# A change to a kernel

A Trainium2 kernel in raw Bass. Each change is traced through the code before it is run; then its result is given, and at the end why.

## The inputs

From the reference program:

~~~python
kernel_name = 'mk_vit_tower_cls_d1_tok_img4096_r4_869221'
~~~

The reference program's inputs, by name, type and shape:

~~~text
x: float32 [32, 128, 64, 2]
cls_tok: float32 [1, 1, 1024]
L0_tok_log_dt: float32 [128]
L0_tok_B: float32 [128, 64, 2]
L0_tok_inv_A_real: float32 [128, 64]
L0_tok_A_imag: float32 [128, 64]
L0_attn_Wq: float32 [1024, 1024]
L0_attn_Wk: float32 [256, 1024]
L0_attn_Wv: float32 [256, 1024]
L0_attn_Wo: float32 [1024, 1024]
L0_ffn_w: float32 [1024, 1024]
L0_ffn_b: float32 [1024]
~~~

## The kernel

This version passes the check below. Parts that the changes do not touch are left out, as marked.

~~~python
from contextlib import ExitStack
from dataclasses import dataclass
import math
from typing import Any
import numpy as np
import concourse.bass as bass
from concourse import mybir
F32 = mybir.dt.float32
F32R = mybir.dt.float32r
BF16 = mybir.dt.bfloat16
I32 = mybir.dt.int32
ALU = mybir.AluOpType
ACT = mybir.ActivationFunctionType
AX = mybir.AxisListType
P = 128
NB = 32
NH = 128
NS = 64
L = 1024
JB = 8
PB = L // JB
HEADS, HKV, DH = 32, 8, 32
GQ = HEADS // HKV
HALVES = HEADS // 16
EC = L // P
KV = HKV * DH
QKV = L + 2 * KV
NBLK = QKV // 512
BK = 512
# ... lines 30 to 73 left out
def number(tile):
    return 2 * tile[0] + tile[1]
def nth(tile):
    return number(tile) + 1
def fixed(tile):
    return isinstance(tile[0], int)
def at(tile, n):
    return fixed(tile) and number(tile) == n
def exists(tile, count):
    return not fixed(tile) or 0 <= number(tile) < count
def has_rows(tile):
    return not fixed(tile) or -1 <= number(tile) < NB
def last_rows(tile):
    return at(tile, -1)
def at_least(eng, sem, value):
    if isinstance(value, int) and value <= 0:
        return
    eng.wait_ge(sem, value)
# ... lines 92 to 177 left out
def mix_stage(nc, ctx, x, log_dt, B, inv_A, A_im, consts, h_dram, sbuf, psum, cst, ident_b, half_c, less_magic, magic,
# ... lines 179 to 181 left out
    def sem(name):
        return ctx.enter_context(nc.semaphore("mix_" + name))
# ... lines 184 to 257 left out
    def gpsimd(pool):
# ... lines 259 to 276 left out
        nc.gpsimd.tensor_tensor(den[:], den[:], te[:], ALU.add).then_inc(den_ready, 1)
# ... lines 278 to 287 left out
    def tensor(pe, between):
# ... lines 289 to 296 left out
        for kind, i in TURNS:
            if kind == "g":
# ... lines 299 to 304 left out
                for q in range(4):
                    part, slot = divmod(4 * i + q, JB)
                    mm = nc.tensor.transpose(g_ps[:, part, slot, :],
                                             dup[:, 4 * i + q].rearrange("h n r -> h (n r)"), ident)
                mm.then_inc(turned, 1)
# ... lines 310 to 320 left out
            if kind == "swap":
                hs = NH // XR
                mm = nc.tensor.matmul(bank[:], swap, c1[:, i * hs:(i + 1) * hs, :].rearrange("p h c -> p (h c)"),
                                      start=True, stop=True)
            elif kind == "x":
                for q in range(4):
                    mm = nc.tensor.transpose(bank[:, q * P:(q + 1) * P],
                                             xin[:, 4 * i + q].rearrange("h n r -> h (n r)"), ident)
            else:
                for q, slot in enumerate((S_DECAY, S_TURN)):
                    mm = nc.tensor.transpose(bank[:, q * P:(q + 1) * P],
                                             dup[:, slot].rearrange("h n r -> h (n r)"), ident)
            mm.then_inc(turned, 1)
        for k in range(NCP):
            pe.wait_ge(powers_ready, k + 1)
            for half in range(2):
                if k > 0:
                    pe.wait_ge(products, 2 * k + half + 1)
                for i in range(PAIRS):
# ... lines 340 to 345 left out
                    for e in range(2):
                        for jj in range(2):
                            h = 2 * i + e
                            slots = slice(jj * (JB // 2), (jj + 1) * (JB // 2))
                            cols = slice((2 * e + jj) * PB, (2 * e + jj + 1) * PB)
                            for term in (m1, m2):
                                mm = nc.tensor.matmul(bank[:, cols],
# ... lines 353 to 355 left out
                    mm.then_inc(rows_ready, 1)
                    if (k, half) == (NCP - 1, 1):
                        between(i)
    def scalar(act, between, load_last_rows):
        def copy_round(r):
# ... lines 361 to 363 left out
            if kind == "x":
                nc.scalar.copy(c1[:, :, 4 * i:4 * i + 4].rearrange("p h c -> p c h"),
                               bank[:].rearrange("p (c h) -> p c h", c=4)).then_inc(turned_out, 1)
            elif kind == "swap":
                hs = NH // XR
                nc.scalar.copy(c2[:, i * hs:(i + 1) * hs, :].rearrange("p h c -> p (h c)"),
                               bank[:]).then_inc(turned_out, 1)
            else:
                nc.scalar.copy(rates[:], bank[:, 0:2 * P].rearrange("p (q h) -> p q h", q=2)).then_inc(turned_out, 1)
        def magnitudes(k, h0, n):
            if h0 == 0:
                at_least(act, rows_ready, 2 * PAIRS * (k - 2))
# ... lines 376 to 380 left out
        def sine(k):
            act.wait_ge(fracs, k + 1)
            at_least(act, powers_ready, k)
# ... lines 384 to 406 left out
        for k in range(NCP):
            for half in range(2):
                if k >= 1:
                    act.wait_ge(rows_stored[half], 16 * JB // 2 * k)
                for i in range(PAIRS):
                    act.wait_ge(rows_ready, unit(k, half, i + 1))
                    nc.scalar.copy(ho[:, half, 2 * i:2 * i + 2, :],
# ... lines 414 to 422 left out
    def vector(v):
# ... lines 424 to 428 left out
        V = nc.vector
# ... lines 430 to 433 left out
        def whole(k):
            v.wait_ge(phases, k + 1)
            at_least(v, fracs, k)
            V.tensor_scalar(kb[:], yb[:, k % 2], MAGIC, -MAGIC, ALU.add, ALU.add).then_inc(wholes, 1)
# ... lines 438 to 442 left out
        link(V.tensor_scalar(tb[:], di[:], 1.0 / (2.0 * math.pi), MAGIC, ALU.mult, ALU.add))
        link(V.tensor_scalar(tb[:], tb[:], -MAGIC, None, ALU.add))
        link(V.scalar_tensor_tensor(ta[:], tb[:], -6.28125, di[:], ALU.mult, ALU.add))
        link(V.scalar_tensor_tensor(ta[:], tb[:], -(2.0 * math.pi - 6.28125), ta[:], ALU.mult, ALU.add))
# ... lines 447 to 452 left out
        for slot in range(1, JB):
            V.tensor_scalar(wj[:, 0, slot - 1, :], turn[:], float(PB * block_of(slot)), 0.25, ALU.mult, ALU.add)
            last = V.tensor_scalar(wj[:, 1, slot - 1, :], turn[:], float(PB * block_of(slot)), None, ALU.mult)
        link(last)
        link(V.tensor_scalar(wk[:], wj[:], MAGIC, -MAGIC, ALU.add, ALU.add))
# ... lines 458 to 460 left out
        for f in (720.0, 120.0, 24.0, 6.0, 2.0, 1.0):
            link(V.scalar_tensor_tensor(em[:], em[:], 1.0 / f, tb[:], ALU.add, ALU.mult))
        for _ in range(6):
            link(V.scalar_tensor_tensor(em[:], em[:], 2.0, em[:], ALU.add, ALU.mult))
# ... lines 465 to 467 left out
        link(V.tensor_scalar(tc[:], tb[:], -1.0, 1.0, ALU.mult, ALU.add))
        link(V.tensor_tensor(tc[:], tc[:], em[:], ALU.mult))
        link(V.tensor_tensor(tc[:], tc[:], tb[:], ALU.subtract))
        link(V.scalar_tensor_tensor(tb[:], em[:], 1.0, s1[:], ALU.add, ALU.mult))
        v.wait_ge(den_ready, 1)
        link(V.reciprocal(den[:], den[:]))
# ... lines 474 to 478 left out
        link(V.tensor_tensor(s2[:], s2[:], tc[:], ALU.add))
        V.scalar_tensor_tensor(s1[:], s1[:], 2.0, den[:], ALU.mult, ALU.mult)
        link(V.scalar_tensor_tensor(s2[:], s2[:], -2.0, den[:], ALU.mult, ALU.mult))
        def times(re, im, t, ar, ai, br, bi, between=lambda: None):
# ... lines 483 to 488 left out
            link(V.tensor_tensor(im, im, t, ALU.add))
        v.wait_ge(phases, 1)
        V.tensor_scalar(kb[:], yb[:, 0], MAGIC, -MAGIC, ALU.add, ALU.add).then_inc(wholes, 1)
# ... lines 492 to 508 left out
        def coefficients(k, half):
            at_least(v, rows_ready, unit(k - 1, half, PAIRS))
# ... lines 511 to 529 left out
        for half in range(2):
# ... lines 531 to 535 left out
        V.tensor_copy(ident_b[:], ident).then_inc(products, 2)
# ... lines 537 to 544 left out
def attention_stage(nc, ctx, cls, h_dram, p_dram, ctx_dram, tail_dram, ml_dram, v0_dram, scale_dram, sbuf, psum, small_sb, cst,
                    ident_b, half_c, less_magic, magic, h_stored, products, rows_out, powers_ready, raw_in, load_w, shared):
    XROUNDS = EC * P // BK
# ... lines 548 to 550 left out
    def sem(name):
        return ctx.enter_context(nc.semaphore("att_" + name))
# ... lines 553 to 556 left out
    cls_sb, w_raw, wq, wq8 = sbuf["cls_sb"], sbuf["w_raw"], sbuf["wq"], sbuf["wq8"]
# ... lines 558 to 563 left out
    ps = [psum[f"att_ps{i}"] for i in range(8)]
    S_BANK = ps[0:4]
    C_BANK = ps[4]
    Y_BANK = ps[5]
# ... lines 568 to 613 left out
    inverse_ready = sem("inverse_ready")
# ... lines 615 to 635 left out
    def x_bank(n, r):
        return C_BANK if r == 1 else Y_BANK
# ... lines 638 to 672 left out
    def load_last_rows(eng, rows, parts):
        eng.wait_ge(rows_out, 8 * NCP)
        for j in parts:
            cols = L // GQ
            eng.dma_start(hbuf[0:NB, 1, j * cols:(j + 1) * cols], rows[NB * j:NB * j + NB]).then_inc(h_end_in, 16)
# ... lines 678 to 682 left out
    def sync(sp, load_ahead):
        def store(b, half):
            sp.wait_ge(ctx_ready, 2 * number(b) + half + 1)
            sp.dma_start(ctx_dram[bass.ds(number(b), 1), :, half * BK:(half + 1) * BK]
# ... lines 687 to 697 left out
        def turn_w(u):
            sp.wait_ge(quantised, u + 1)
            sp.dma_start(wq8[:, :, u * P:(u + 1) * P], wq[:, u % 2, :], transpose=True).then_inc(w_turned[u % 2], 16)
# ... lines 701 to 719 left out
        def body(t):
            c = shifted(t, -2)
            if exists(shifted(t, 2), NB) and fixed(t) and number(t) <= 0:
# ... lines 723 to 765 left out
        for half in range(2):
            sp.wait_ge(h_stored[half], 16 * JB // 2 * NCP)
        iterations(sp, body)
    def gpsimd(pool, lower_ahead):
# ... lines 770 to 773 left out
        def rope_sum(t, blk):
            cols = KV if blk == 0 else BK
# ... lines 776 to 779 left out
            elif blk == 0:
                at_least(pool, k_turned, number(t))
                dst = rsk[:]
            else:
                at_least(pool, q_turned, 2 * number(t) + blk - 1)
                dst = rsq[:]
            G.tensor_tensor(dst, ra[rows, 0:cols], rb[rows, 0:cols], ALU.add
                            ).then_inc(rope_ready, NBLK if last_rows(t) else 1)
        def normalise(n, r):
# ... lines 789 to 791 left out
            cols = slice(r * BK, (r + 1) * BK)
            G.tensor_scalar(xn[:, cols], hbuf[:, n[1], cols], mv[:, 0:1], rstd[:], ALU.subtract, ALU.mult
                            ).then_inc(xn_ready, 1)
        def round_w(u):
            pool.wait_ge(winv_ready, u + 1)
            G.tensor_scalar(w_raw[:, u % 4, :], w_raw[:, u % 4, :], winv[:, u:u + 1], MAGIC, ALU.mult, ALU.add
# ... lines 798 to 800 left out
        def normalise_p(b, g):
            n = STEPS * number(b) + g
            pool.wait_ge(inverse_ready, n + 1)
# ... lines 804 to 814 left out
        def body(t):
# ... lines 816 to 825 left out
            for s in range(STEPS):
                if s == 2 and exists(b, NB):
                    pool.wait_ge(v_stored, nth(b) + 1)
                    if not fixed(b) or number(b) >= 2:
# ... lines 830 to 866 left out
    def pe_round(pe, r):
# ... lines 868 to 879 left out
        bank = ps[r % 4 + (4 if r < R_MIX else 0)]
        for q in range(4):
            src = xn[:, (4 * i + q) * P:(4 * i + q + 1) * P] if kind == "x" else \
                raw[i // EC][:, q, (i % EC) * P:(i % EC + 1) * P]
            mm = nc.tensor.transpose(bank[:, q * P:(q + 1) * P], src, ident)
        mm.then_inc(turned, 1)
    def tensor(pe, turn_wo, project_ahead):
        PARTS = ((xT_hi, w_hi), (xT_hi, w_lo), (xT_lo, w_hi))
        def project(t, n0, n1):
            for n in range(n0, n1):
                blk, r = divmod(n, EC * 3)
                e, part = divmod(r, 3)
                q = NBLK * nth(t) + blk
                bank = PROJ[(t[1] + blk) % 2]
                if r == 0:
                    if not (at(t, 0) and blk == 0):
                        at_least(pe, rot_ready, q - 1)
                    if blk == 2:
                        pe.wait_ge(v_stored, nth(t) + 1)
                    if at(t, 0) and blk == 1:
                        pe.wait_ge(v_stored, 1)
                    if last_rows(t):
                        pe.wait_ge(hi_done, R_MIX + XROUNDS)
                        pe.wait_ge(lo_done, R_MIX + XROUNDS)
                    if at(t, 0) and blk > 0:
                        pe.wait_ge(hi_done, R_ALL - EC * (2 - blk))
                        pe.wait_ge(lo_done, R_ALL - EC * (2 - blk))
                if blk == 0 and r in (0, EC * 3 // 2):
                    half = r // (EC * 3 // 2)
                    pe.wait_ge(x_hi, 2 * nth(t) + half + 1)
                    pe.wait_ge(x_lo, 2 * nth(t) + half + 1)
                x_part, w_part = PARTS[part]
                tok = 0 if blk == 0 and not last_rows(t) else 1
                mm = nc.tensor.matmul(bank[:], x_part[:, t[1], e, tok:tok + P], w_part[blk][:, e, :],
                                      start=(r == 0), stop=(r == EC * 3 - 1))
                if r == EC * 3 - 1:
                    mm.then_inc(projected, NBLK if last_rows(t) else 1)
        def turn_k(t):
            u = number(t)
            pe.wait_ge(rope_ready, NBLK * nth(t) + 1)
            at_least(pe, q_stored, 2 * u)
            pe.wait_ge(x_lo, 2 * nth(t) + 2)
            for a in range(HALVES):
                mm = nc.tensor.transpose(Y_BANK[:, a * P:(a + 1) * P], rsk[:, a * P:(a + 1) * P], ident)
            mm.then_inc(k_turned, 1)
        def turn_q(b, half):
# ... lines 926 to 933 left out
            for q in range(GQ):
                mm = nc.tensor.transpose(Y_BANK[:, q * P:(q + 1) * P], rsq[:, q * P:(q + 1) * P], ident)
            mm.then_inc(q_turned, 1)
        def turn_x(n, r):
            pe.wait_ge(xn_ready, XROUNDS * nth(n) + r + 1)
            at_least(pe, x_lo, 2 * nth(n))
            at_least(pe, k_stored, number(n))
            if r == 1 and exists(shifted(n, -3), NB):
                pe.wait_ge(ctx_ready, 2 * number(shifted(n, -3)) + 1)
            for q in range(4):
                mm = nc.tensor.transpose(x_bank(n, r)[:, q * P:(q + 1) * P],
                                         xn[:, (4 * r + q) * P:(4 * r + q + 1) * P], ident)
            mm.then_inc(x_turned, 1)
        def scores(b, half):
            at_least(pe, masked, STEPS * number(b) + 4 * half)
            pe.wait_ge(q_stored, 2 * number(b) + half + 1)
            pe.wait_ge(k_stored, number(b) + 1)
            for q in range(GQ):
                for j in range(4):
                    rows = slice(DH * j, DH * (j + 1))
                    mm = nc.tensor.matmul(S_BANK[j][:, q * P:(q + 1) * P], qT[rows, half, q, :],
                                          kT[rows, b[1], half, :], start=True, stop=True)
            mm.then_inc(scored, 1)
        def weigh(b, half):
# ... lines 958 to 960 left out
            at_least(pe, ctx_ready, 2 * u + half)
            if half == 1 and exists(shifted(b, 3), NB):
                pe.wait_ge(x_lo, 2 * nth(shifted(b, 3)) + 2)
            for j in range(4):
                g = 4 * half + j
                for q in range(GQ):
                    mm = nc.tensor.matmul(C_BANK[DH * q:DH * (q + 1), j * P:(j + 1) * P],
# ... lines 968 to 970 left out
            mm.then_inc(weighed, 1)
        def body(t):
# ... lines 973 to 976 left out
            for s in range(STEPS):
# ... lines 978 to 981 left out
                if has_rows(t):
                    project(t, min(s * per_step, count), min(s * per_step + ahead, count))
# ... lines 984 to 998 left out
                if has_rows(t):
                    project(t, min(s * per_step + ahead, count), min((s + 1) * per_step, count))
# ... lines 1001 to 1005 left out
    def act_round(act, r):
# ... lines 1007 to 1010 left out
        bank = ps[r % 4 + (4 if r < R_MIX else 0)]
        if kind == "x":
            nc.scalar.copy(xT_hi[:, :, 4 * i:4 * i + 4, 0],
                           bank[:].rearrange("p (c k) -> p c k", c=4)[:, :, 0].unsqueeze(1)
                           .to_broadcast([P, 2, 4])).then_inc(hi_done, 1)
        else:
            nc.scalar.copy(w_hi[i // EC][:, i % EC, :], bank[:]).then_inc(hi_done, 1)
    def scalar(act, copy_wo, upper_ahead, load_wo, load_first):
        def store_k(t):
            act.wait_ge(k_turned, number(t) + 1)
            nc.scalar.copy(kT[:, t[1]], Y_BANK[:, 0:HALVES * P].rearrange("p (a k) -> p a k", a=HALVES)
                           ).then_inc(k_stored, 1)
        def store_q(t, half):
            act.wait_ge(q_turned, 2 * number(t) + half + 1)
            at_least(act, q_saved, 2 * number(t) + half - 1)
            nc.scalar.copy(qT[:, half], Y_BANK[:].rearrange("p (q k) -> p q k", q=GQ)).then_inc(q_stored, 1)
        def exponentials(b, g):
            n = STEPS * number(b) + g
            act.wait_ge(negmax_ready, n + 1)
            at_least(act, p_turned, n - 3)
# ... lines 1031 to 1035 left out
        def split_x(n, r):
            act.wait_ge(x_turned, 2 * nth(n) + r + 1)
            nc.scalar.copy(xT_hi[:, n[1], 4 * r:4 * r + 4, 1:WHOLE],
                           x_bank(n, r)[:].rearrange("p (c k) -> p c k", c=4)).then_inc(x_hi, 1)
        def store_v(t):
            bank = PROJ[t[1]]
            act.wait_ge(rot_ready, NBLK * nth(t) + (NBLK if last_rows(t) else 1))
            if last_rows(t):
                for half in range(2):
                    act.wait_ge(h_stored[half], 16 * JB // 2 * NCP)
                nc.scalar.copy(v_end[0:NB], bank[0:NB, KV:2 * KV]).then_inc(v_stored, 1)
                return
            at_least(act, v_moved, number(t))
            nc.scalar.copy(v_new[:], bank[:, KV:2 * KV]).then_inc(v_stored, 1)
        def context(b, half):
            u = 2 * number(b) + half
            act.wait_ge(weighed, u + 1)
            at_least(act, ctx_stored[half], 16 * number(b))
            at_least(act, ctx_saved, u - 1)
            nc.scalar.copy(ctxo[:, half, :], C_BANK[:]).then_inc(ctx_ready, 1)
        def quantise_w(u):
# ... lines 1057 to 1063 left out
            at_least(act, w_turned[u % 2], 16 * (u // 2))
            nc.scalar.activation(wq[:, u % 2, :], w_raw[:, u % 4, :], ACT.Identity, bias=less_magic[:]
                                 ).then_inc(quantised, 1)
        def body(t):
            b, c, n = shifted(t, -1), shifted(t, -2), shifted(t, 1)
            for s in range(STEPS):
                if s == 0 and exists(shifted(t, 2), NB) and not (fixed(t) and number(t) <= 0):
# ... lines 1071 to 1108 left out
    def vector(v, lower_wo, finish_ahead):
        V = nc.vector
# ... lines 1111 to 1122 left out
        def statistics(n):
# ... lines 1124 to 1129 left out
            for q in range(2):
                V.bn_stats(st[rows, q, :], hbuf[rows, n[1], q * BK:(q + 1) * BK]).then_inc(stats, 1)
# ... lines 1132 to 1135 left out
            V.tensor_scalar(ve[rows], mv[rows, 1:2], 1e-5, None, ALU.add).then_inc(var_ready, 1)
        def normalise_last_rows(n):
# ... lines 1138 to 1140 left out
            for r in range(XROUNDS):
                cols = slice(r * BK, (r + 1) * BK)
                V.tensor_scalar(xn[rows, cols], hbuf[rows, n[1], cols], mv[rows, 0:1], rstd[rows],
# ... lines 1144 to 1150 left out
        def rotate(t, blk):
            n = NBLK * nth(t) + blk
            heads = HKV if blk == 0 else BK // DH
# ... lines 1154 to 1164 left out
            at_least(v, rope_ready, n)
# ... lines 1166 to 1172 left out
        def part_turned(b, g):
            n = STEPS * number(b) + g
            v.wait_ge(p_ready, n + 1)
            at_least(v, p_parted[g % 2], 256 * number(b) + 64 * (g // 2))
# ... lines 1177 to 1181 left out
        def mask(b, g):
            n = STEPS * number(b) + g
            v.wait_ge(scored, 2 * number(b) + g // 4 + 1)
            at_least(v, exp_done, n - 1)
            V.tensor_tensor(sm[:, g % 2], S_BANK[g % 4][:].rearrange("p (q k) -> p q k", q=GQ),
                            cst[:, C_MASK:C_MASK + P].unsqueeze(1).to_broadcast([P, GQ, P]),
                            ALU.add).then_inc(masked, 1)
        def row_maximum(b, g):
            n = STEPS * number(b) + g
            if g == 0 and (not fixed(b) or number(b) >= 2):
# ... lines 1192 to 1195 left out
        def inverse(b, g):
            n = STEPS * number(b) + g
            v.wait_ge(exp_done, n + 1)
            at_least(v, p_ready, n - 1)
            V.reciprocal(ri[:, g % 2, :], ml[:, b[1], 1, heads_of(g)]).then_inc(inverse_ready, 1)
        def scale_w(u):
# ... lines 1202 to 1208 left out
            V.reciprocal(winv[:, u:u + 1], wsc[:, u:u + 1]).then_inc(winv_ready, 1)
# ... lines 1210 to 1249 left out
        def cls_statistics():
            v.wait_ge(cls_in, 16)
            for q in range(2):
                V.bn_stats(st[:, q, :], cls_sb[:, q * BK:(q + 1) * BK]).then_inc(cls_stats, 1)
# ... lines 1254 to 1256 left out
            V.tensor_scalar(ve[:], mv[:, 1:2], 1e-5, None, ALU.add).then_inc(cls_var_ready, 1)
# ... lines 1258 to 1274 left out
def ffn_stage(nc, ctx, bias, h_dram, ctx_dram, tail_dram, v0_dram, scale_dram, ml_dram, out, sbuf, psum, cst, ident_b, half_c,
              small_sb, wo_in, shared, x_turned, scored, rope_ready, xn_ready, exp_done):
    NT = NB + 1
    WO_ROUNDS = 2 * EC
    PER_HALF = 3 * EC
    TURN_COUNT = 16
    def sem(name):
        return ctx.enter_context(nc.semaphore("ffn_" + name))
    wo_raw, wo_hi, wo_lo, wq8 = sbuf["wo_raw"], sbuf["wo_hi"], sbuf["wo_lo"], sbuf["wq8"]
    w_scale, bias_sb, ctx_in = sbuf["w_scale"], sbuf["bias_sb"], sbuf["ctx_in"]
    h_in = [sbuf["h_in0"], sbuf["h_in1"]]
    cT_hi, cT_lo, h1, hb, xn, xr = sbuf["cT_hi"], sbuf["cT_lo"], sbuf["h1"], sbuf["hb"], sbuf["f_xn"], sbuf["xr"]
    ya, yo, xq, xqT, ctxo = sbuf["ya"], sbuf["yo"], sbuf["xq"], sbuf["xqT"], sbuf["ctxo"]
    prod, ctx_end, c_end = sbuf["prod"], sbuf["ctx_end"], sbuf["c_end"]
    q_end, k_end, v_end = sbuf["q_end"], sbuf["k_end"], sbuf["v_end"]
    ml_end, s_end, nm_end, e_end, w_end = sbuf["ml_end"], sbuf["s_end"], sbuf["nm_end"], sbuf["e_end"], sbuf["w_end"]
    st, mv, ve, rstd, gate, xm, xs, xi = small_sb
    ident = cst[:, C_ID:C_ID + P]
    C_BANK = [psum["ffn_c0"], psum["ffn_c1"]]
# ... lines 1294 to 1299 stand in the diff
    wo_lo_done = sem("wo_lo_done")
    scales_in = sem("scales_in")
    bias_in = sem("bias_in")
    ctx_loaded = [sem(f"ctx_loaded{i}") for i in range(2)]
# ... lines 1304 to 1314 left out
    normed = sem("normed")
    max_ready = sem("max_ready")
    scale_ready = sem("scale_ready")
    inverse_ready = sem("inverse_ready")
# ... lines 1319 to 1324 stand in the diff
    out_ready = sem("out_ready")
    last_ready = sem("last_ready")
    out_stored = [sem(f"out_stored{i}") for i in range(2)]
    c_end_turned = sem("c_end_turned")
# ... lines 1329 to 1332 left out
    end_ready = sem("end_ready")
    weighed, masked, p_parted, p_turned = shared["weighed"], shared["masked"], shared["p_parted"], shared["p_turned"]
    ctx_ready = shared["ctx_ready"]
    ctx_stored, ctx_saved, ml_stored = shared["ctx_stored"], shared["ctx_saved"], shared["ml_stored"]
    q_saved = shared["q_saved"]
    rest_out, scales_out, v_stored = shared["rest_out"], shared["scales_out"], shared["v_stored"]
# ... lines 1339 to 1344 stand in the diff
        body((0, 0))
        body((0, 1))
        body((1, 0))
# ... lines 1348 to 1355 left out
    def load_ctx(sp, n):
        if not fixed(n) or number(n) >= 2:
# ... lines 1358 to 1365 left out
    def load_h(sp, n):
        if not fixed(n) or number(n) >= 2:
# ... lines 1368 to 1376 left out
    def load_ahead(sp, i, s):
# ... lines 1378 to 1382 left out
        if (i, s) == (0, 6):
            sp.wait_ge(scored, 2 * NB)
            sp.dma_start(bias_sb[:], bias.rearrange("(a o) -> a o", a=1).to_broadcast([P, L])).then_inc(bias_in, 16)
        if (i, s) == (1, 5):
# ... lines 1387 to 1391 left out
            sp.dma_start(w_scale[:], scale_dram.to_broadcast([P, L])).then_inc(scales_in, 16)
        if (i, s) == (1, 6):
            turn_xq(sp, (0, 1))
    def turn_xq(sp, c):
        if fixed(c) and number(c) < 2:
            sp.wait_ge(xq_ready, number(c) + 1)
        sp.dma_start(xqT[:, c[1]], xq[:, c[1], :], transpose=True).then_inc(xq_turned[c[1]], 16)
    def sync(sp):
        def store(c):
            if last_rows(c):
# ... lines 1402 to 1409 stand in the diff
                             yo[:, c[1], :]).then_inc(out_stored[c[1]], 16)
        def body(t):
            if at(t, NB - 2):
                sp.wait_ge(end_ready, 1)
                sp.dma_start(tail_dram[0:NB], ctx_end[0:NB]).then_inc(rest_out, 16)
            c, n, m = shifted(t, -1), shifted(t, 1), shifted(t, 2)
# ... lines 1416 to 1427 stand in the diff
            if at(t, 2):
                sp.wait_ge(v0_out, 16)
                for q in range(GQ):
# ... lines 1431 to 1437 left out
        for p in range(2):
            sp.wait_ge(out_stored[p], 16 * ((NT + 1 - p) // 2 + (p == NB % 2)))
# ... lines 1440 to 1442 left out
    def lower_ctx(eng, vec, n, r):
        eng.wait_ge(c_hi, 2 * number(n) + r + 1)
        vec.tensor_tensor(cT_lo[:, n[1], 4 * r:4 * r + 4, :].rearrange("p c k -> p (c k)"), turned_ctx(n, r),
                          cT_hi[:, n[1], 4 * r:4 * r + 4, :].rearrange("p c k -> p (c k)").bitcast(F32),
                          ALU.subtract).then_inc(c_lo, 1)
    def lower_ahead(pool, i, s):
        n = {(0, 1): (0, 0), (0, 4): (0, 1), (1, 0): (1, 0)}.get((i, s))
        if n is not None:
            for r in range(2):
                lower_ctx(pool, nc.gpsimd, n, r)
        if (i, s) == (0, 6):
            inverse_deviation(pool, (0, 0))
    def gpsimd(pool):
        def save_last_ctx():
            pool.wait_ge(ctx_ready, 2 * NB)
# ... lines 1458 to 1463 stand in the diff
            if exists(n, NT) and not last_rows(n) and not (fixed(n) and number(n) < AHEAD + 1):
                for r in range(2):
                    lower_ctx(pool, nc.gpsimd, n, r)
# ... lines 1467 to 1474 stand in the diff
                    cols = slice(half * BK, (half + 1) * BK)
                    if half == 0:
# ... lines 1477 to 1493 stand in the diff
        u = number(t)
        for n in range(n0, n1):
            half, r = divmod(n, PER_HALF)
            e, part = divmod(r, 3)
            if n == 0:
                pe.wait_ge(c_hi, 2 * u + 2)
                pe.wait_ge(c_lo, 2 * u + 2)
            if r == 0:
                at_least(pe, resid, 2 * u + half - 1)
            c_part, w_part = PARTS[part]
            mm = nc.tensor.matmul(O_BANK[half][:], c_part[:, t[1], e, :], w_part[:, e, half * BK:(half + 1) * BK],
                                  start=(r == 0), stop=(r == PER_HALF - 1))
            if r == PER_HALF - 1:
                mm.then_inc(out_proj, 1)
    def turn_wo(pe, r, rot_ready, q_stored):
# ... lines 1509 to 1520 left out
        for q in range(4):
            mm = nc.tensor.transpose(WO_BANK[r % 4][:, q * P:(q + 1) * P],
                                     wo_raw[:, 4 * b + q, f * P:(f + 1) * P], ident)
        mm.then_inc(wo_turned, 1)
    def project_ahead(pe, i, s):
# ... lines 1526 to 1530 left out
        if n is not None:
            t, part = divmod(n, 4)
            project(pe, divmod(t, 2), part * PER_HALF // 2, (part + 1) * PER_HALF // 2)
    def copy_wo(act, r):
        b, f = divmod(r, EC)
        act.wait_ge(wo_turned, r + 1)
        nc.scalar.copy(wo_hi[:, f, b * BK:(b + 1) * BK], WO_BANK[r % 4][:]).then_inc(wo_hi_done, 1)
    def lower_wo(v, r):
        b, f = divmod(r, EC)
        v.wait_ge(wo_hi_done, r + 1)
        nc.vector.tensor_tensor(wo_lo[:, f, b * BK:(b + 1) * BK], WO_BANK[r % 4][:],
                                wo_hi[:, f, b * BK:(b + 1) * BK].bitcast(F32), ALU.subtract).then_inc(wo_lo_done, 1)
    def upper_ctx(act, n):
        if not fixed(n) or number(n) >= 2:
# ... lines 1545 to 1547 left out
        for r in range(2):
            if last_rows(n):
                act.wait_ge(c_turned, r + 1)
            nc.scalar.copy(cT_hi[:, n[1], 4 * r:4 * r + 4, :].rearrange("p c k -> p (c k)"),
# ... lines 1552 to 1556 left out
    def tensor(pe):
        def turn_last_rows(n, r):
            pe.wait_ge(ctx_loaded[n[1]], 16 * (n[0] + 1))
            for q in range(4):
                mm = nc.tensor.transpose(C_BANK[r][:, q * P:(q + 1) * P],
                                         ctx_in[:, n[1], (4 * r + q) * P:(4 * r + q + 1) * P], ident)
            mm.then_inc(c_turned, 1)
        def turn_q_end():
            pe.wait_ge(q_saved, 2 * NB)
            for c in range(EC):
                mm = nc.tensor.transpose(C_BANK[c // 4][0:NB, (c % 4) * P:(c % 4 + 1) * P], q_end[:, c, :], ident)
            mm.then_inc(q_end_turned, 1)
        def turn_c_end():
            pe.wait_ge(ctx_saved, 2 * NB)
            pe.wait_ge(end_args, 1)
# ... lines 1572 to 1594 stand in the diff
                turn_q_end()
            if at(t, 3):
                turn_c_end()
        pe.wait_ge(masked, 8 * NB)
# ... lines 1599 to 1601 left out
    def scalar(act):
        def body(t):
            c, n = shifted(t, -1), shifted(t, 1)
            if exists(n, NT) and not last_rows(n) and not (fixed(n) and number(n) < AHEAD):
                upper_ctx(act, n)
            if last_rows(n):
                upper_ctx(act, n)
# ... lines 1609 to 1614 stand in the diff
        u = number(t)
        cols = slice(half * BK, (half + 1) * BK)
        if half == 0:
            v.wait_ge(h_loaded[t[1]], 16 * (t[0] + 1))
            at_least(v, biased, u - 1)
        v.wait_ge(out_proj, 2 * u + half + 1)
        V.tensor_tensor(h1[:, t[1], cols], O_BANK[half][:], h_in[t[1]][:, cols], ALU.add).then_inc(resid, 1)
        v.wait_ge(resid, 2 * u + half + 1)
        V.bn_stats(st[:, half, :], h1[:, t[1], cols]).then_inc(stats, 1)
    def variance(v, t):
        V = nc.vector
# ... lines 1626 to 1630 left out
        V.tensor_scalar(ve[:], mv[:, 1:2], 1e-5, None, ALU.add).then_inc(var_ready, 1)
# ... lines 1632 to 1638 left out
    def vector(v):
        V = nc.vector
        def quantise(t):
            u = number(t)
            v.wait_ge(rstd_ready, u + 1)
            V.tensor_scalar(xn[:], h1[:, t[1], :], mv[:, 0:1], rstd[:], ALU.subtract, ALU.mult).then_inc(normed, 1)
# ... lines 1645 to 1653 stand in the diff
            if not fixed(t) or u >= 2:
                v.wait_ge(xq_turned[t[1]], TURN_COUNT * t[0])
            V.tensor_scalar(xq[:, t[1], :], xr[:], -MAGIC, None, ALU.add).then_inc(xq_ready, 1)
        def scale_out(c, half):
            u = number(c)
            cols = slice(half * BK, (half + 1) * BK)
            if at(c, 0) and half == 0:
                v.wait_ge(scales_in, 16)
# ... lines 1662 to 1676 stand in the diff
        linked = [0]
        def link(ins):
            linked[0] += 1
            ins.then_inc(end_link, 1)
            v.wait_ge(end_link, linked[0])
        def end_scores():
            v.wait_ge(p_turned, 8 * NB)
            v.wait_ge(q_end_turned, 1)
            for a in range(HALVES):
                t = V.tensor_tensor(prod[R, a * BK:(a + 1) * BK].rearrange("p (q r) -> p q r", q=GQ),
# ... lines 1687 to 1689 left out
            link(V.tensor_reduce(s_end[R], prod[R].rearrange("p (h d) -> p h d", d=DH), AX.X, ALU.add))
# ... lines 1691 to 1693 left out
            V.tensor_tensor(w_end[R, 1], nm_end[R], s_end[R], ALU.add).then_inc(end_args, 1)
        def end_weights():
            v.wait_ge(end_exp, 1)
            link(V.tensor_tensor(e_end[R, 0], e_end[R, 0], ml_end[R, 1], ALU.mult))
            link(V.tensor_tensor(s_end[R], e_end[R, 0], e_end[R, 1], ALU.add))
            link(V.reciprocal(s_end[R], s_end[R]))
            link(V.tensor_tensor(w_end[R], e_end[R], s_end[R].unsqueeze(1).to_broadcast([NB, 2, HEADS]), ALU.mult))
            for a in range(HALVES):
                heads = slice(16 * a, 16 * a + 16)
                t = V.tensor_tensor(
                    prod[R, a * BK:(a + 1) * BK].rearrange("p (j q d) -> p j q d", q=GQ, j=4),
# ... lines 1705 to 1709 left out
        def end_context():
            v.wait_ge(c_end_turned, 1)
            for a in range(HALVES):
                heads = slice(16 * a, 16 * a + 16)
                t = V.tensor_tensor(
                    ctx_end[R, a * BK:(a + 1) * BK].rearrange("p (j q d) -> p j q d", q=GQ, j=4),
                    C_BANK[a][R].rearrange("p (j q d) -> p j q d", q=GQ, j=4),
                    w_end[R, 0, heads].rearrange("p (q j) -> p j q", q=GQ).unsqueeze(3)
                    .to_broadcast([NB, 4, GQ, DH]), ALU.mult)
            link(t)
# ... lines 1720 to 1739 stand in the diff
            if at(t, 2):
                end_weights()
            if at(t, 3):
                end_context()
# ... lines 1744 to 1747 left out
def program(nc, x, cls_tok, log_dt, B, inv_A, A_im, Wq, Wk, Wv, Wo, w, bias, consts, out):
# ... lines 1749 to 1755 left out
    with ExitStack() as ctx:
        sbuf = overlaid(nc, ctx, MIX, MIX_LOOP, WEIGHTS, RAW, W_PREP, ATTENTION, WO_RAW, FFN)
        psum = overlaid_banks(
            nc, ctx,
# ... lines 1760 to 1766 stand in the diff
            return ctx.enter_context(nc.semaphore(name))
        cst = sb("cst", (C_KEEP,))
        ident_b = sb("ident_b", (P,), BF16)
        half_c = sb("half_c", (1,))
        less_magic = sb("less_magic", (1,))
        magic = sb("magic", (1,))
# ... lines 1773 to 1779 stand in the diff
        products = sem("mix_products")
        rows_out = sem("mix_rows_out")
        powers_ready = sem("mix_powers_ready")
        shared = {name: sem(name) for name in ("v_stored", "rope_ready", "masked", "p_turned", "weighed",
# ... lines 1784 to 1788 left out
        def load_qkv(sp):
# ... lines 1790 to 1792 left out
            for b in range(1, NBLK):
                for j in range(4):
                    sp.dma_start(sbuf[f"raw{b}"][DH * j:DH * (j + 1)],
                                 Wq[(b - 1) * BK + j * P:(b - 1) * BK + (j + 1) * P, :]
                                 .rearrange("(q d) e -> d q e", d=DH)).then_inc(raw_in[b], 16)
        def load_wo(act, i):
            b, half = divmod(i, 2)
            cols = slice(half * BK, (half + 1) * BK)
            act.dma_start(sbuf["wo_raw"][:, 4 * b:4 * b + 4, cols],
                          Wo[b * BK:(b + 1) * BK, cols].rearrange("(t p) f -> p t f", p=P)).then_inc(wo_in[i], 16)
        def load_w(sp, rows, i):
            return sp.dma_start(rows, w[2 * i * P:2 * (i + 1) * P, :].rearrange("(t p) i -> p t i", p=P))
        mix = mix_stage(nc, ctx, x, log_dt, B, inv_A, A_im, consts, h_dram, sbuf, psum, cst, ident_b, half_c, less_magic, magic,
                        h_stored, products, rows_out, powers_ready, load_qkv)
        att, turn_first, copy_first, load_cls, load_last_rows, x_turned, scored, rope_ready, xn_ready, exp_done = attention_stage(
            nc, ctx, cls_tok, h_dram, p_dram, ctx_dram, tail_dram, ml_dram, v0_dram, scale_dram, sbuf, psum, att_small, cst,
            ident_b, half_c, less_magic, magic, h_stored, products, rows_out, powers_ready, raw_in, load_w, shared)
        ffn, load_first, load_ahead, turn_wo, project_ahead, copy_wo, upper_ahead, lower_wo, finish_ahead, lower_ahead = ffn_stage(
            nc, ctx, bias, h_dram, ctx_dram, tail_dram, v0_dram, scale_dram, ml_dram, out, sbuf, psum, cst, ident_b, half_c,
# ... lines 1812 to 1854 left out
~~~

## The check

Each version is built for the chip and then run in the instruction-level simulator with its race detector on. The run must end, and the outputs must be finite and agree with the reference within bounds. A version can fail by a data race, a semaphore race, a deadlock, NaN or inf, wrong values, a read of memory that it has not written, or a refusal by the build. The simulator fills memory that was never written with NaN and refuses most reads of bytes that still belong to an earlier tile.

## Change 1, to the kernel above

~~~diff
--- before.py
+++ after.py
@@ -1294,6 +1294,8 @@
     Y_BANK = [psum["ffn_y0"], psum["ffn_y1"]]
     O_BANK = [psum["ffn_o0"], psum["ffn_o1"]]
     WO_BANK = [psum["ffn_o0"], psum["ffn_w0"], psum["ffn_w1"], psum["ffn_o1"]]
+    END_BANK = [psum["ffn_w0"], psum["ffn_w1"]]
+    XQ_BANK = psum["ffn_xq"]
     AHEAD = 3
     wo_turned = sem("wo_turned")
     wo_hi_done = sem("wo_hi_done")
@@ -1319,6 +1321,8 @@
     rounded = sem("rounded")
     xq_ready = sem("xq_ready")
     xq_turned = [sem(f"xq_turned{i}") for i in range(2)]
+    end_xq_turned = sem("end_xq_turned")
+    end_xq_stored = sem("end_xq_stored")
     dense = sem("dense")
     scaled = sem("scaled")
     biased = sem("biased")
@@ -1339,6 +1343,14 @@
     v0_out = shared["v0_out"]
     def last_rows(t):
         return at(t, NB)
+    def scale_of(t):
+        return xs[:, 2 if last_rows(t) else t[1], :]
+    def with_bias(t):
+        return prod[:] if last_rows(t) else hb[:, t[1], :]
+    def output_rows(t):
+        return xr[:] if last_rows(t) else yo[:, t[1], :]
+    def dense_bank(t):
+        return END_BANK if at(t, NB - 1) else Y_BANK
     def turned_ctx(n, r):
         return C_BANK[r][:] if last_rows(n) else ctx_in[:, n[1], r * BK:(r + 1) * BK]
     def iterations(eng, body):
@@ -1402,8 +1414,8 @@
                 sp.wait_ge(last_ready, 1)
                 for p in range(2):
                     sp.wait_ge(out_stored[p], 16 * NB // 2)
-                sp.dma_start(out[:, P, :], yo[0:NB, c[1], :]).then_inc(out_stored[c[1]], 16)
-                sp.dma_start(out[:, 0, :], yo[NB:2 * NB, c[1], :]).then_inc(out_stored[c[1]], 16)
+                sp.dma_start(out[:, P, :], output_rows(c)[0:NB]).then_inc(out_stored[c[1]], 16)
+                sp.dma_start(out[:, 0, :], output_rows(c)[NB:2 * NB]).then_inc(out_stored[c[1]], 16)
             else:
                 sp.wait_ge(out_ready, number(c) + 1)
                 sp.dma_start(out[bass.ds(number(c), 1), 1:P + 1, :].rearrange("a t e -> (a t) e"),
@@ -1416,12 +1428,12 @@
             if exists(m, NT) and not (fixed(m) and number(m) < AHEAD + 1):
                 load_ctx(sp, m)
             turned_ahead = fixed(c) and number(c) < 2
-            if exists(c, NT) and not turned_ahead:
+            if exists(c, NT) and not turned_ahead and not last_rows(c):
                 sp.wait_ge(xq_ready, number(c) + 1)
                 sp.wait_ge(dense, 2 * number(c) - 2)
             if exists(n, NT) and not (fixed(n) and number(n) < AHEAD):
                 load_h(sp, n)
-            if exists(c, NT) and not turned_ahead:
+            if exists(c, NT) and not turned_ahead and not last_rows(c):
                 turn_xq(sp, c)
             if exists(shifted(t, -2), NT):
                 store(shifted(t, -2))
@@ -1458,6 +1470,11 @@
             nc.gpsimd.tensor_copy(c_end[:, GQ:2 * GQ, NB - 1:NB],
                                   ctxo[:, 1, :].rearrange("p (q k) -> p q k", q=GQ)[:, :, P - 1:P]
                                   ).then_inc(ctx_saved, 1)
+        def add_up(c):
+            pool.wait_ge(biased, number(c) + 1)
+            pool.wait_ge(scaled, 2 * number(c) + 2)
+            at_least(pool, out_stored[c[1]], 16 * c[0])
+            nc.gpsimd.tensor_tensor(yo[:, c[1], :], ya[:, c[1], :], hb[:, c[1], :], ALU.add).then_inc(out_ready, 1)
         def body(t):
             u = number(t)
             c, n = shifted(t, -1), shifted(t, 1)
@@ -1467,8 +1484,10 @@
             if exists(t, NT):
                 if not at(t, 0):
                     inverse_deviation(pool, t)
-                if not fixed(t) or u >= 2:
+                if (not fixed(t) or u >= 2) and not last_rows(t):
                     pool.wait_ge(out_ready, u - 1)
+                if last_rows(t):
+                    pool.wait_ge(end_ready, 1)
                 if at(t, 0):
                     pool.wait_ge(bias_in, 16)
                 for half in range(2):
@@ -1477,17 +1496,17 @@
                         pool.wait_ge(normed, u + 1)
                     else:
                         pool.wait_ge(xq_ready, u + 1)
-                    done = nc.gpsimd.tensor_tensor(hb[:, t[1], cols], h1[:, t[1], cols], bias_sb[:, cols], ALU.add)
+                    done = nc.gpsimd.tensor_tensor(with_bias(t)[:, cols], h1[:, t[1], cols], bias_sb[:, cols], ALU.add)
                 done.then_inc(biased, 1)
             if at(t, 1):
                 for r in range(2):
                     lower_ctx(pool, nc.gpsimd, (1, 1), r)
                 save_last_ctx()
-            if exists(c, NT) and not last_rows(c):
-                pool.wait_ge(biased, number(c) + 1)
-                pool.wait_ge(scaled, 2 * number(c) + 2)
-                at_least(pool, out_stored[c[1]], 16 * c[0])
-                nc.gpsimd.tensor_tensor(yo[:, c[1], :], ya[:, c[1], :], hb[:, c[1], :], ALU.add).then_inc(out_ready, 1)
+            if at(t, NB):
+                add_up((c[0], 0))
+                add_up(c)
+            elif exists(c, NT) and not last_rows(c) and not at(c, NB - 2):
+                add_up(c)
         iterations(pool, body)
     PARTS = ((cT_hi, wo_hi), (cT_hi, wo_lo), (cT_lo, wo_hi))
     def project(pe, t, n0, n1):
@@ -1572,23 +1591,39 @@
             for c in range(EC):
                 mm = nc.tensor.transpose(C_BANK[c // 4][:, (c % 4) * P:(c % 4 + 1) * P], c_end[:, c, :], ident)
             mm.then_inc(c_end_turned, 1)
+        def turn_last_xq(c):
+            pe.wait_ge(xq_ready, number(c) + 1)
+            for q in range(EC):
+                mm = nc.tensor.transpose(XQ_BANK[:, q * P:(q + 1) * P], xq[:, c[1], q * P:(q + 1) * P], ident_b[:])
+                if q % 4 == 3:
+                    mm.then_inc(end_xq_turned, 1)
         def dense_layer(c, half):
             u = number(c)
-            if half == 0:
+            if half == 0 and not last_rows(c):
                 pe.wait_ge(xq_turned[c[1]], TURN_COUNT * (c[0] + 1))
-            at_least(pe, scaled, 2 * u + half - 1)
+            if last_rows(c):
+                pe.wait_ge(scaled, 2 * (NB - 2) + half + 1)
+            elif not at(c, NB - 1):
+                at_least(pe, scaled, 2 * u + half - 1)
             for e in range(EC):
-                mm = nc.tensor.matmul(Y_BANK[half][:], xqT[:, c[1], e, :], wq8[:, e, half * BK:(half + 1) * BK],
+                if last_rows(c) and half == 0 and e % 4 == 0:
+                    pe.wait_ge(end_xq_stored, e // 4 + 1)
+                mm = nc.tensor.matmul(dense_bank(c)[half][:], xqT[:, c[1], e, :], wq8[:, e, half * BK:(half + 1) * BK],
                                       start=(e == 0), stop=(e == EC - 1))
             mm.then_inc(dense, 1)
         def body(t):
             c, n = shifted(t, -1), shifted(t, 1)
-            if exists(t, NT) and not (fixed(t) and number(t) < AHEAD):
-                project(pe, t, 0, 2 * PER_HALF)
             if last_rows(n):
                 turn_last_rows(n, 0)
                 turn_last_rows(n, 1)
-            if exists(c, NT):
+            if exists(t, NT) and not (fixed(t) and number(t) < AHEAD):
+                project(pe, t, 0, 2 * PER_HALF)
+            if at(t, NB):
+                dense_layer((c[0], 0), 0)
+                dense_layer((c[0], 0), 1)
+            if last_rows(c):
+                turn_last_xq(c)
+            if exists(c, NT) and not at(c, NB - 2):
                 dense_layer(c, 0)
                 dense_layer(c, 1)
             if at(t, 0):
@@ -1609,6 +1644,12 @@
             if at(t, 2):
                 act.wait_ge(end_args, 1)
                 nc.scalar.activation(e_end[0:NB], w_end[0:NB], ACT.Exp).then_inc(end_exp, 1)
+            if last_rows(t):
+                act.wait_ge(dense, 2 * (NB - 2) + 2)
+                for r in range(2):
+                    act.wait_ge(end_xq_turned, r + 1)
+                    nc.scalar.copy(xqT[:, t[1], 4 * r:4 * r + 4, :].rearrange("p c k -> p (c k)"),
+                                   XQ_BANK[:, r * BK:(r + 1) * BK]).then_inc(end_xq_stored, 1)
         iterations(act, body)
     def residual(v, t, half):
         V = nc.vector
@@ -1645,9 +1686,9 @@
             v.wait_ge(normed, u + 1)
             V.tensor_reduce(xm[:], xn[:], AX.X, ALU.max, apply_absolute_value=True).then_inc(max_ready, 1)
             v.wait_ge(max_ready, u + 1)
-            V.tensor_scalar(xs[:, t[1], :], xm[:], 1.0 / 127.0, 1e-8, ALU.mult, ALU.max).then_inc(scale_ready, 1)
+            V.tensor_scalar(scale_of(t), xm[:], 1.0 / 127.0, 1e-8, ALU.mult, ALU.max).then_inc(scale_ready, 1)
             v.wait_ge(scale_ready, u + 1)
-            V.reciprocal(xi[:], xs[:, t[1], :]).then_inc(inverse_ready, 1)
+            V.reciprocal(xi[:], scale_of(t)).then_inc(inverse_ready, 1)
             v.wait_ge(inverse_ready, u + 1)
             V.tensor_scalar(xr[:], xn[:], xi[:], MAGIC, ALU.mult, ALU.add).then_inc(rounded, 1)
             v.wait_ge(rounded, u + 1)
@@ -1662,15 +1703,14 @@
                 v.wait_ge(weighed, 2 * NB)
             v.wait_ge(dense, 2 * u + half + 1)
             at_least(v, out_ready, u - 1)
-            V.scalar_tensor_tensor(ya[:, c[1], cols], Y_BANK[half][:], xs[:, c[1], :], w_scale[:, cols],
+            V.scalar_tensor_tensor(ya[:, c[1], cols], dense_bank(c)[half][:], scale_of(c), w_scale[:, cols],
                                    ALU.mult, ALU.mult).then_inc(scaled, 1)
         def add_last(c, half):
             u = number(c)
             cols = slice(half * BK, (half + 1) * BK)
             v.wait_ge(biased, u + 1)
             v.wait_ge(scaled, 2 * u + half + 1)
-            v.wait_ge(out_stored[c[1]], 16 * c[0])
-            done = V.tensor_tensor(yo[:, c[1], cols], ya[:, c[1], cols], hb[:, c[1], cols], ALU.add)
+            done = V.tensor_tensor(output_rows(c)[:, cols], ya[:, c[1], cols], with_bias(c)[:, cols], ALU.add)
             if half == 1:
                 done.then_inc(last_ready, 1)
         R = slice(0, NB)
@@ -1720,20 +1760,23 @@
             V.tensor_tensor(ctx_end[R], ctx_end[R], prod[R], ALU.add).then_inc(end_ready, 1)
         def body(t):
             c, n = shifted(t, -1), shifted(t, 1)
+            if last_rows(n):
+                lower_ctx(v, V, n, 0)
+                lower_ctx(v, V, n, 1)
             if exists(t, NT) and not (at(t, 0) or at(t, 1)):
                 residual(v, t, 0)
                 residual(v, t, 1)
             if exists(t, NT) and not at(t, 0):
                 variance(v, t)
-            if last_rows(n):
-                lower_ctx(v, V, n, 0)
-                lower_ctx(v, V, n, 1)
             if exists(t, NT):
                 quantise(t)
+            if at(t, NB):
+                scale_out((c[0], 0), 0)
+                scale_out((c[0], 0), 1)
             if at(t, 2):
                 end_scores()
             for half in range(2):
-                if exists(c, NT):
+                if exists(c, NT) and not at(c, NB - 2):
                     scale_out(c, half)
                 if last_rows(c):
                     add_last(c, half)
@@ -1760,7 +1803,8 @@
             [(f"mix_ps{i}", (BK,), F32) for i in range(4)] + [("mix_g", (2, JB, NH), F32)],
             [(f"att_ps{i}", (BK,), F32) for i in range(8)],
             [("ffn_c0", (BK,), F32), ("ffn_c1", (BK,), F32), ("ffn_y0", (BK,), F32), ("ffn_y1", (BK,), F32),
-             ("ffn_w0", (BK,), F32), ("ffn_w1", (BK,), F32), ("ffn_o0", (BK,), F32), ("ffn_o1", (BK,), F32)])
+             ("ffn_w0", (BK,), F32), ("ffn_w1", (BK,), F32), ("ffn_o0", (BK,), F32), ("ffn_o1", (BK,), F32)],
+            [("ffn_xq", (2 * BK,), BF16)])
         def sb(name, shape, dt=F32):
             return ctx.enter_context(nc.sbuf_tensor(name, [P] + list(shape), dt))
         def sem(name):
@@ -1773,7 +1817,7 @@
         att_small = (sb("ml", (2, 2, HEADS)), sb("ri", (2, GQ)), sb("st", (2, 6)), sb("mv", (2,)), sb("ve", (1,)),
                      sb("rstd", (1,)), sb("gate", (1,)), sb("wmax", (EC,)), sb("wsc", (EC,)), sb("winv", (EC,)))
         ffn_small = (sb("ffn_st", (2, 6)), sb("ffn_mv", (2,)), sb("ffn_ve", (1,)), sb("ffn_rstd", (1,)),
-                     sb("ffn_gate", (1,)), sb("xm", (1,)), sb("xs", (2, 1)), sb("xi", (1,)))
+                     sb("ffn_gate", (1,)), sb("xm", (1,)), sb("xs", (3, 1)), sb("xi", (1,)))
         raw_in = [sem(f"raw_in{i}") for i in range(NBLK)]
         wo_in = [sem(f"wo_in{i}") for i in range(4)]
         h_stored = [sem(f"h_stored{i}") for i in range(2)]
~~~

### Trace

1. The diff, hunk by hunk.
- New names: `END_BANK` (ffn_w0, ffn_w1), `XQ_BANK` (ffn_xq), and semaphores `end_xq_turned`, `end_xq_stored`.
- Helpers: `scale_of`, `with_bias`, `output_rows`, `dense_bank`.
- SP: the last store reads `xr`, and no `turn_xq` is issued for tile 32.
- Pool: `add_up`; tile 32's bias sum goes to `prod` behind `end_ready`; `add_up(30)` moves to t=32.
- PE: `turn_last_xq`, new waits in `dense_layer`, dense of 30 moved to t=32, and `turn_last_rows` before `project`.
- ACT: at t=32, two copies from `XQ_BANK` to `xqT`.
- DVE: `scale_of`, `dense_bank`, `add_last` without its `out_stored` wait, `lower_ctx` first, and `scale_out(30)` at t=32.
- Allocation: `ffn_xq` of 2*BK BF16 in its own overlay list; `xs` grows to 3 (4 bytes).

2. Tiles at the end. NB=32 and NT=33. Tile 30=(15,0), 31=(15,1), 32=(16,0). PE runs project 31 at t=31; project 32, dense 30, dense 31 at t=32; dense 32 at t=33. Increments of `dense` stay in tile order: 61,62 for 30; 63,64 for 31; 65,66 for 32. DVE emits scale_out 30 and 31 at t=32 and 32 at t=33, so `scaled` keeps the same order.

3. Do the dense banks get overwritten early? Dense 30 waits `scaled` at 59 and 60, which are tile 29's reads of Y. Dense 31 writes w0 and w1, whose last users under those names were the Wo rounds; DVE's `scaled` increments come later on its in-order queue than `lower_wo`, and `lower_wo` waits for the ACT copy through `wo_hi_done`. Dense 32 writes Y after `scaled` 61 and 62, tile 30's two reads. Each bank is free.

4. Is there a cycle at t=31? DVE starts with `lower_ctx(32)`, waiting `c_hi`. ACT's upper_ctx(32) waits `c_turned`, and PE now issues `turn_last_rows` before project 31, behind only the ctx load of tile 32, requested at t=30. DVE then reaches residual 31. Project 32 waits `resid` 63 and 64, given at t=31 by DVE. No cycle there.

5. t=32 progress. Pool: inverse_deviation(32), `end_ready` (given by DVE at t=3), `normed` 33, `xq_ready` 33, then add_up(30) on `scaled` 62 and add_up(31) on 64. DVE: quantise(32) waits `xq_turned[0]` at 16*16=256, transposes 0 to 30, the last issued by SP at t=31 behind `xq_ready` 31 and `dense` 58. scale_out(30) needs `out_ready` 29, scale_out(31) needs 30 (add_up(29) at t=30), scale_out(32) needs 31. All of these arrive.

6. Pool at t=31 waits `out_ready` 30, given at t=30. For tile 32 the removed wait protected hb slot 0; `prod` replaces it, and its last reader is the `end_context` add that increments `end_ready`. `h1` slot 0 is rewritten by residual(32) after `biased` 31, tile 30's bias sum. Those removals are covered.

7. `xr` as output. quantise(32) reads `xr` before raising `xq_ready` 33. add_last at t=33 follows scale_out(32), which waits `dense` 65, and PE got there through `xq_ready` 33. The old reader is finished. The store waits `last_ready`. `ya` slot 0 is protected by `out_ready` 31. `xs[:,2]` is written and read by DVE with `scale_ready` between, and slots 0 and 1 keep tiles 30 and 31.

8. `xqT` slot 0. ACT overwrites it after `dense` 62, so tile 30's matmuls have read it. PE waits `end_xq_stored` 1 before e=0 and 2 before e=4. The layout matches the DMA transpose: column q*P+token holds `xq[token, q*P+p]`. The transpose keeps the input type, BF16 into BF16, and pairs are aligned with unit step. Legal.

9. Where does `ffn_xq` lie? It is 1024 × 2 = 2048 bytes, exactly one bank's worth. The body of `overlaid_banks` is left out; by its name and lists it should start at the first bank, with ffn_c0. C_BANK[0]'s last readers are upper_ctx(32) and lower_ctx(32), and project(32) waits `c_hi` and `c_lo` before them on PE's queue. The old contents are done with.

10. Overlap inside that bank. PE: `nc.tensor.transpose(XQ_BANK[:, q * P:(q + 1) * P], ...)` for q=0..7, with `if q % 4 == 3: mm.then_inc(end_xq_turned, 1)`. Each q writes 256 bytes per partition; q=0..3 fill bytes 0 to 1023, q=4..7 fill 1024 to 2047. ACT: `act.wait_ge(end_xq_turned, r + 1)`, then a copy of `XQ_BANK[:, r * BK:(r + 1) * BK]`. With r=0 it starts at count 1 and reads bytes 0 to 1023 on all partitions.

11. Does anything hold q=4..7 until that copy ends? Between q=3 and q=4 PE has no wait. PE first waits `end_xq_stored` in `dense_layer`, after q=7. ACT's other wait, `dense` 62, was met before t=33's transposes. So PE writes and ACT reads have no order, in one bank and all four quadrants. The bytes are disjoint, but the Trainium skill's PSUM page says that any two engines on the same bank and quadrant collide whatever the address, and that guarding must go by bank.

12. Could the bytes straddle two banks, halving cleanly? A 2048-byte tensor holding 1024 bytes per half would need to start mid-bank; every other entry in the lists is a whole number of banks, so it starts on a boundary. The older code also respects this: each `turned` or `c_turned` increment covers a whole 512-fp32 bank, and `store_v` waits `rot_ready` before ACT reads other columns of a bank DVE reads. The suspicion stands.

13. Ranking. Waits, counts, slot reuse and layouts hold up on the printed lines. The one fault is the unordered ACT read against PE writes in `XQ_BANK`, present on every schedule because no semaphore path exists. The expected first failure is a PSUM bank conflict reported as a data race. The remaining doubt is a detector that looks only at bytes, and the unseen overlay helper.

Verdict before the run: it fails with a data race (chance of passing: 14 in 100).

### Result

The version failed with a data race.

~~~text
PsumBankConflict: PSUM bank conflict (core 0): Activation READ(ffn_xq) and the earlier PE WRITE(ffn_xq) both use PSUM bank 0, partitions 0-31, and nothing orders them: the earlier instruction is PE instruction #7850 and engine Activation is only synchronized with PE instructions through #7846.
Prior Instruction I-5170 :  PE Matmult out=[dt.bfloat16@ffn_xq_set+896:[[1024, 128], [1, 128]]] in=[dt.bfloat16@ident_b_set:[[128, 128], [1, 128]], dt.bfloat16@xq_set+896:[[2048, 128], [1, 128]]] start_tensor_calc=True stop_tensor_calc=True is_transpose=True tile_size=(128, 128) tile_position=(0, 0)  update:S[ffn_end_xq_turned]++1
Current Instruction I-6451 : ACT TensorCopy wait:S[ffn_end_xq_turned]>=1 out=[dt.bfloat16@xqT_set:[[2048, 128], [1, 512]]] in=[dt.bfloat16@ffn_xq_set:[[1024, 128], [1, 512]]]  update:S[ffn_end_xq_stored]++1
~~~

## Trying a fix

Step 11 found it: PE #7850 is the q=7 transpose (`ffn_xq_set+896`), and Activation, released by `ffn_end_xq_turned`>=1, knows PE only through #7846, q=3. Both touch bank 0. The ACT wait must cover all eight transposes; their increments may stay.

~~~diff
--- before.py
+++ after.py
@@ -1647,6 +1647,6 @@
             if last_rows(t):
                 act.wait_ge(dense, 2 * (NB - 2) + 2)
+                act.wait_ge(end_xq_turned, 2)
                 for r in range(2):
-                    act.wait_ge(end_xq_turned, r + 1)
                     nc.scalar.copy(xqT[:, t[1], 4 * r:4 * r + 4, :].rearrange("p c k -> p (c k)"),
                                    XQ_BANK[:, r * BK:(r + 1) * BK]).then_inc(end_xq_stored, 1)
~~~

Count 2 comes with the q=7 transpose, so both copies start after PE's last write to `XQ_BANK`. PE's later matmuls write the Y banks and still wait for `end_xq_stored`. No cycle appears, since PE issues all eight transposes without waiting for ACT. The remaining risk is a fault hidden behind the conflict, such as `c_lo` rising from both DVE and Pool around t=31; likely Pool's `inverse_deviation` orders those, so passing is probable. Chance of passing: 86 in 100.

The patched version passed the check.

The run confirms that holding both ACT copies until count 2 ends the bank conflict; the patched version was not run on a chip. It cures the fault and gives up the overlap of the first copy with q=4..7. "must cover all eight transposes" is too strong: separate banks for the halves would also do. The forecast's ordering of `c_lo` through `inverse_deviation` guessed at left-out lines, and the pass does not prove that path.

## Why change 1 failed

The deciding rule is that two engines need an order per bank and quadrant, whatever the columns; the Trainium skill's PSUM page states it, and the message applies it to two accesses at disjoint columns. Before the change tile 32 took the SP's DMA transpose into `xqT`, behind `xq_ready`, so no PSUM tile was shared here.

A chip would be exposed too: the page measured TensorE writes against ScalarE reads at disjoint columns raising `PSUM_COLLISION`, with wrong data. Change 1 was not run on a chip, so whether the two accesses meet in time there is not shown.

The trace in hindsight. The forecast was right. Step 11 decided it; steps 10 and 12 supplied the byte ranges and closed the escape of a mid-bank start. Step 12 has one false clause: "each `turned` or `c_turned` increment covers a whole 512-fp32 bank". The rates round turns two slots, `bank[:, q * P:(q + 1) * P]` for q=0,1, which is 256 columns; what holds there is that every write of the round precedes its increment. The finding does not rest on it. Steps 9 and 12 inferred the placement from the left-out body of `overlaid_banks`; the message confirms bank 0 for both accesses. The result also settles the doubt in step 13: between two engines in PSUM the detector orders by bank and quadrant, not by bytes. The patched version passed with the allocation unchanged and the ACT wait alone altered.

To carry over. When a change signals a PSUM tile in parts so that another engine can read early, compute the bytes per part from the dtype: a half of 512 BF16 elements is only 1024 bytes, so both halves of a tile that starts on a bank boundary share one 2048-byte bank, and with nothing ordering the two engines the reader can collide with the writes still to come in the same quadrants.
